# A change to a kernel

A Trainium2 kernel in raw Bass. Each change is traced through the code before it is run; then its result is given, and at the end why.

## The inputs

The reference program's inputs, by name, type and shape:

~~~text
dense_ctx: float32 [512, 16]
ids: int32 [512, 32]
tbl_0: float32 [1000, 16]
tbl_1: float32 [1250, 16]
tbl_2: float32 [1000, 16]
tbl_3: float32 [125000, 16]
tbl_4: float32 [1000, 16]
tbl_5: float32 [1000, 16]
tbl_6: float32 [125000, 16]
tbl_7: float32 [12500, 16]
tbl_8: float32 [1250, 16]
tbl_9: float32 [1000, 16]
tbl_10: float32 [12500, 16]
tbl_11: float32 [125000, 16]
tbl_12: float32 [1000, 16]
tbl_13: float32 [12500, 16]
tbl_14: float32 [12500, 16]
tbl_15: float32 [12500, 16]
tbl_16: float32 [12500, 16]
tbl_17: float32 [1250, 16]
tbl_18: float32 [1000, 16]
tbl_19: float32 [1250, 16]
tbl_20: float32 [1000, 16]
tbl_21: float32 [1250, 16]
tbl_22: float32 [125000, 16]
tbl_23: float32 [1000, 16]
tbl_24: float32 [1000, 16]
tbl_25: float32 [1000, 16]
tbl_26: float32 [1250, 16]
tbl_27: float32 [12500, 16]
tbl_28: float32 [12500, 16]
tbl_29: float32 [12500, 16]
tbl_30: float32 [1250, 16]
tbl_31: float32 [125000, 16]
W_top1: float32 [272, 512]
b_top1: float32 [512]
W_top2: float32 [512, 256]
b_top2: float32 [256]
W_top3: float32 [256, 1]
L0_rec_W0: float32 [128, 1024]
L0_rec_b0: float32 [128]
L0_rec_W1: float32 [128, 2048]
L0_rec_b1: float32 [128]
L0_rec_W2: float32 [128, 2048]
L0_rec_b2: float32 [128]
~~~

## The kernel

This version passes the check below. Parts that the changes do not touch are left out, as marked.

~~~python
from contextlib import ExitStack
from dataclasses import dataclass
import concourse.bass as bass
from concourse import mybir
P = 128
FIELDS, EMBED, BATCH = 32, 16, 512
HALF = 64
ROWS = 32
CHUNKS = BATCH // ROWS
N = ROWS * EMBED
GATHERS = FIELDS * ROWS // P
GROUP = 4
TILES = FIELDS * HALF // P
GROUPS = TILES // GROUP
ROT = FIELDS // 2
COPIES = 3
Z_SLOTS, PAIR_SLOTS, X_SLOTS = 5, 4, 4
X0_LOADS, SMALL, TOPS = GROUP + 1, 2, COPIES + 2
BUSY = 56
AHEAD = 3
F32 = mybir.dt.float32
F32R = mybir.dt.float32r
I32 = mybir.dt.int32
U32 = mybir.dt.uint32
ALU = mybir.AluOpType
ACT = mybir.ActivationFunctionType
AX = mybir.AxisListType
# ... lines 28 to 39 left out
class Step:
# ... lines 41 to 44 left out
    pairs: tuple
    def by(self, *engines):
        return [pair for pair in self.pairs if pair.by in engines]
TURN = ((1, 0), (2, 0), (1, 1), (2, 1), (0, 0), (1, 2), (1, 3), (2, 2), (2, 3))
OF = {0: 1, 1: 0, 2: -1}
FIRST = ([(1, 0, k) for k in range(GROUPS)] + [(2, 0, 0), (0, 1, 0)] + [(2, 0, k) for k in range(1, GROUPS)]
         + [(1, 1, 0), (0, 2, 0)] + [(1, 1, k) for k in range(1, GROUPS)])
SPLIT = ((1, 0, 1), (1, 1, 1), (2, 1, 1), (2, 2, 1))
AT = {(0, 0, 0): 0, (0, 0, 1): 2} | {of: GROUP + 2 * n for n, of in enumerate(SPLIT)}
def hands(layer, chunk, k):
    return tuple("pool" if chunk and (layer, k, i) in AT else "tensor" for i in range(2))
def plan():
    counts = {"group": 0, "tensor": 0, "vector": 0, "pool": 0, "split": 0}
    def step(layer, chunk, k):
        pairs = []
        for i, by in enumerate(hands(layer, chunk, k)):
            pairs.append(Pair(layer, chunk, k, i, counts["group"], by, counts[by], counts["split"]))
            counts[by] += 1
            counts["split"] += by != "tensor"
        counts["group"] += 1
        return Step(layer, chunk, k, pairs[0].group, tuple(pairs))
    start = step(0, 0, 0)
    order = FIRST + [(layer, c + OF[layer], k) for c in range(2, CHUNKS + 1) for layer, k in TURN
                     if c + OF[layer] < CHUNKS]
    return start, [step(*of) for of in order]
START, PLAN = plan()
STEPS = {(step.layer, step.chunk, step.k): step for step in PLAN} | {(0, 0, 0): START}
BY_GROUP = {step.group: step for step in STEPS.values()}
PLACE = {(step.layer, step.chunk, step.k): n for n, step in enumerate(PLAN)}
SUM01, SUM2 = 1, 4
def outputs():
    at = {(0, c): PLACE[1, c, 0] for c in range(CHUNKS)}
    at |= {(1, c): PLACE[2, c - 1, GROUPS - 1] if c >= 2 else PLACE[2, c, 0] for c in range(CHUNKS)}
    at |= {(2, c): PLACE[2, c + 1, 0] if c else PLACE[1, 1, 1] for c in range(CHUNKS - 1)}
    return at
OUTPUTS = outputs()
def behind():
    due = {n: [] for n in range(len(PLAN))}
    for n, step in enumerate(PLAN):
        for pair in step.by("vector", "pool"):
            due[min(n + 2, len(PLAN) - 1)].append(pair)
    return due
BEHIND = behind()
ORDER = list(START.pairs)
for n, step in enumerate(PLAN):
    ORDER += step.by("tensor") + BEHIND[n]
OPENS = {(pair.layer, pair.chunk): pair for pair in reversed(ORDER)}
CLOSES = {(pair.layer, pair.chunk): pair for pair in ORDER}
LAST1 = max((pair for step in PLAN for pair in step.by("pool") if step.layer < 2), key=lambda pair: pair.split)
LAST_SLOT = max((pair for step in PLAN for pair in step.by("pool") if pair.split % PAIR_SLOTS == PAIR_SLOTS - 1),
                key=lambda pair: pair.split)
assert LAST_SLOT.chunk < CHUNKS - 1 and AT[SPLIT[1]] + 2 == 2 * N // P and SPLIT[1][0] == 1
def flat(tiles):
    return tiles.rearrange("p t o -> p (t o)")
def dlrm_tower(nc, idx_in, row0_in, ident_in, sel_in, signs_in, columns_in, table, dense, w0_in, w12_in, w_top1, w_top2, out):
    with ExitStack() as ctx:
        def sb(name, shape, dt=F32):
            return ctx.enter_context(nc.sbuf_tensor(name, shape, dt))
        def psum(name):
            return ctx.enter_context(nc.psum_tensor(name, [P, N], F32))
        def sem(name):
            return ctx.enter_context(nc.semaphore(name))
        x_dram = nc.dram_tensor("x_scratch", (CHUNKS, 2 * FIELDS, N), F32, kind="Internal").ap()
        idx = sb("idx", [P, CHUNKS * GATHERS], I32)
        row0 = sb("row0", [P, CHUNKS * GATHERS], I32)
        rows_all = sb("rows_all", [P, CHUNKS * GATHERS], I32)
        ident = sb("ident", [P, P])
        signs = sb("signs", [P, 4])
        gathered = sb("gathered", [P, X_SLOTS, GATHERS, EMBED])
        x_pair = sb("x_pair", [P, 2, TILES, N])
# ... lines 115 to 124 left out
        w_low = sb("w_low", [P, GROUP + 2 * len(SPLIT), P], F32R)
        wl_high = sb("wl_high", [P, P], F32R)
        wl_parts = sb("wl_parts", [P, P], F32R)
        columns = sb("columns", [P, 11])
        bias, bt1, bt2, wt3 = columns[:, 0:3], columns[:, 3:7], columns[:, 7:9], columns[:, 9:11]
        kept01 = sb("kept01", [P, 2, N])
        kept2 = sb("kept2", [P, N])
        sum01 = sb("sum01", [P, BATCH])
        sum2 = sb("sum2", [P, BATCH])
        dense_rows = sb("dense_rows", [P, BATCH // P, COPIES, EMBED])
        dense_high = sb("dense_high", [COPIES * EMBED, BATCH], F32R)
        dense_parts = sb("dense_parts", [COPIES * EMBED, BATCH], F32R)
        result = sb("result", [1, BATCH])
        wd_high = sb("wd_high", [COPIES * EMBED, N], F32R)
        wd_parts = sb("wd_parts", [COPIES * EMBED, N], F32R)
        w0 = z[:, 2].rearrange("p t n -> p (t n)")[:, 0:(2 * GROUP + 1) * P].rearrange("p (t o) -> p t o", o=P)
        w_sym = z[:, 3].rearrange("p t n -> p (t n)")[:, 0:GROUP * P].rearrange("p (t o) -> p t o", o=P)
        x_first = x_rot[0:FIELDS, 0, :]
        sel = x_rot[0:FIELDS, 1:3].rearrange("p t n -> p (t n)")[:, 0:X0_LOADS * P].rearrange("p (t o) -> p t o", o=P)
        hid1 = x_pair[:, 0, 0:4, :]
        hid2 = x_pair[:, 0, 4:6, :]
        wt1 = x_pair[:, 0, 6:8, :]
        wt2 = flat(x_pair[:, 0, 8:10, :])
        wd = x_pair[0:COPIES * EMBED, 0, 10, :]
        wt1_high, wt1_low = z_high[:, PAIR_SLOTS - 1], z_low[:, PAIR_SLOTS - 1]
        wt2_high, wt2_low = [flat(w[:, 0:2 * N // P]) for w in (w_high, w_low)]
        sum01_high, sum01_low = zl_high[:], zl_parts[:]
        sum2_high, sum2_low = z_high[:, 0, 0], z_low[:, 0, 0]
        hid1_high, hid1_low = [parts[:, 1:3].rearrange("p s i n -> p (s i) n") for parts in (z_high, z_low)]
        acc = [psum("acc0"), psum("acc1"), psum("acc2")]
        h1 = psum("h1")
        h2 = [psum("h2_even"), psum("h2_odd")]
        x_bank = psum("x_bank")
        spare = psum("spare")
        dense_bank = spare
        banks = [[acc[0], acc[0]], [spare, acc[1]], [x_bank, acc[2]]]
        out_bank = acc[2]
        top_bank = [h1, h2[0], x_bank, spare]
# ... lines 163 to 168 left out
        dense_rounded = sem("dense_rounded")
        dense_here, dense_turned, dense_ready = sem("dense_here"), sem("dense_turned"), sem("dense_ready")
# ... lines 171 to 176 left out
        z_made, first_made = sem("z_made"), sem("first_made")
        last_made, last_high, last_parts = sem("last_made"), sem("last_high"), sem("last_parts")
        high_made, low_dve, low_pool = sem("high_made"), sem("low_dve"), sem("low_pool")
        pairs_used, direct_used = sem("pairs_used"), sem("direct_used")
        h_ready = [sem("h1_ready"), sem("h2_ready")]
        kept_out = [sem("kept0_out"), sem("kept1_out"), sem("kept2_out")]
        sum01_made, sum2_made = sem("sum01_made"), sem("sum2_made")
        top1_done, hid1_made, hid1_rounded, hid1_ready = (sem("top1_done"), sem("hid1_made"), sem("hid1_rounded"),
                                                          sem("hid1_ready"))
        top2_done, hid2_act, hid2_dve, top3_done = sem("top2_done"), sem("hid2_act"), sem("hid2_dve"), sem("top3_done")
        top_rounded, top_split, sum_rounded, sum_split = (sem("top_rounded"), sem("top_split"), sem("sum_rounded"),
                                                          sem("sum_split"))
        result_ready, out_stored = sem("result_ready"), sem("out_stored")
        def slot_of(pair):
            return pair.split % PAIR_SLOTS
        def products_of(pair):
            return z[:, pair.group % Z_SLOTS, 2 * pair.i:2 * pair.i + 2]
        def weights_of(layer, k, i):
            first = TILES * (layer - 1) + GROUP * k + 2 * i
            return w_direct[:, first:first + 2]
        def wait_made(eng, step):
            eng.wait_ge(z_made, step.group)
        def bank_of(pair):
            return banks[pair.layer][pair.chunk % 2]
        def load_half(eng, c, k, a):
            rows = x_dram[c, ROT * a + GROUP * k:ROT * a + GROUP * (k + 1), :]
            eng.dma_start(x_pair[HALF * a:HALF * (a + 1), c % 2, GROUP * k:GROUP * (k + 1), :],
                          rows.unsqueeze(0).to_broadcast([HALF, GROUP, N])).then_inc(xp_here[c % 2][k], 16)
        def store_x(eng, c):
            eng.wait_ge(gather_done[c % X_SLOTS], 16 * GATHERS * (c // X_SLOTS + 1))
            for half in range(2):
                rows = x_dram[c, half * FIELDS:(half + 1) * FIELDS, :]
                eng.dma_start(rows.rearrange("f (q n) -> (f q) n", q=GROUP),
                              gathered[:, c % X_SLOTS].rearrange("p j e -> p (j e)")).then_inc(x_stored[c % 2], 16)
        def load_x0(eng, c):
            eng.wait_ge(x_stored[c % 2], 32 * (c // 2 + 1))
            x = x_dram[c]
            eng.dma_start(x_rep[:], x[0:FIELDS].unsqueeze(1).to_broadcast([FIELDS, GROUP, N])).then_inc(x0_here, 16)
            for j in range(GROUP):
                rotated = bass.AP(x.tensor, x.offset + (1 + GROUP * j) * N, [[N, FIELDS], [N, GROUP], [1, N]])
                eng.dma_start(x_rot[:, j, :], rotated).then_inc(x0_here, 16)
        block = ctx.enter_context(nc.Block())
        @block.sync
        def _(sp):
            sp.dma_start(idx[:], idx_in).then_inc(idx_here, 16)
            sp.dma_start(row0[:], row0_in).then_inc(idx_here, 16)
            sp.dma_start(flat(w0), w0_in).then_inc(w0_here, 16)
            for layer in range(2):
                sp.dma_start(flat(w_direct[:, layer * TILES:(layer + 1) * TILES]), w12_in[layer]).then_inc(
                    w12_here[layer], 16)
            def load_pair(c, k):
                sp.wait_ge(x_stored[c % 2], 32 * (c // 2 + 1))
                for a in range(2):
                    load_half(sp, c, k, a)
            sp.wait_ge(gather_done[0], 16 * GATHERS)
            sp.dma_start(x_first, gathered[:, 0].rearrange("p j e -> p (j e)")).then_inc(first_here, 16)
            store_x(sp, 0)
            sp.wait_ge(x_stored[0], 32)
            for k in range(GROUPS):
                load_half(sp, 0, k, 0)
            store_x(sp, 1)
            sp.wait_ge(start_done, 1)
            load_x0(sp, 1)
            for k in range(GROUPS):
                load_pair(1, k)
            for step in PLAN:
                if step.layer == 1 and step.k == 0 and step.chunk + 2 < CHUNKS:
                    store_x(sp, step.chunk + 2)
                if step.layer == 0 and step.chunk + 1 < CHUNKS:
                    wait_made(sp, step)
                    sp.wait_ge(last_made, step.chunk + 1)
                    load_x0(sp, step.chunk + 1)
                if step.layer == 2 and step.chunk + 2 < CHUNKS:
                    wait_made(sp, step)
                    load_pair(step.chunk + 2, step.k)
            wait_made(sp, STEPS[1, CHUNKS - 1, GROUPS - 1])
            wait_made(sp, STEPS[2, CHUNKS - 2, GROUPS - 1])
            tops = [(wd[EMBED * i:EMBED * (i + 1)], w_top1[2 * P:, :]) for i in range(COPIES)] + [
                (wt1, w_top1[0:2 * P, :].rearrange("(k p) n -> p k n", p=P)),
                (wt2.rearrange("p (k n) -> p k n", k=4), w_top2.rearrange("(k p) n -> p k n", p=P))]
            assert len(tops) == TOPS
            for dst, src in tops:
                sp.dma_start(dst, src).then_inc(top_here, 16)
            sp.wait_ge(result_ready, 1)
            sp.dma_start(out.rearrange("b o -> o b"), result[:]).then_inc(out_stored, 16)
            sp.wait_ge(out_stored, 16)
        @block.gpsimd
        def _(pool):
            def gather(c, j):
                rows = rows_all[:, c * GATHERS + j:c * GATHERS + j + 1]
                pool.indirect_dma_start(
                    gathered[:, c % X_SLOTS, j, :], None, table,
                    bass.IndirectOffsetOnAxis(ap=rows.bitcast(U32), axis=0),
                ).then_inc(gather_done[c % X_SLOTS], 16)
            pool.wait_ge(rows_made, 1)
            for c in range(AHEAD):
                for j in range(GATHERS):
# ... lines 274 to 290 left out
        def _(dve):
# ... lines 292 to 294 left out
            nc.vector.tensor_tensor(flat(w_sym), flat(w0[:, 0:GROUP]), flat(w0[:, GROUP:2 * GROUP]),
                                    ALU.add).then_inc(sym_made, 1)
            dve.wait_ge(w_rounded, 1)
            nc.vector.tensor_tensor(flat(w_low[:, 0:GROUP]), flat(w_sym), flat(w_high[:, 0:GROUP]).bitcast(F32),
                                    ALU.subtract).then_inc(w_ready, 1)
            dve.wait_ge(small_here, 16 * SMALL)
            dve.wait_ge(w_rounded, 2)
            nc.vector.scalar_tensor_tensor(out=wl_parts[:], in0=wl_high[:].bitcast(F32), scalar=signs[:, 1:2],
                                           in1=w0[:, 2 * GROUP], op0=ALU.mult, op1=ALU.add).then_inc(w_ready, 1)
            def free_slot(step):
                if step.group < Z_SLOTS:
                    return
                before = BY_GROUP[step.group - Z_SLOTS]
                for by, left in (("tensor", direct_used), ("pool", low_pool), ("vector", low_dve)):
                    pairs = before.by(by)
                    if pairs:
                        dve.wait_ge(left, pairs[-1].count + 1)
            def products0(step):
                dve.wait_ge(x0_here, X0_LOADS * 16 * step.chunk)
                nc.vector.tensor_tensor(z[:, step.group % Z_SLOTS], x_rep[:].unsqueeze(1).to_broadcast([P, GROUP, N]),
                                        x_rot[:], ALU.mult).then_inc(z_made, 1)
            def products(step):
                chunk, k = step.chunk, step.k
                if step.layer == 1:
                    dve.wait_ge(xp_here[chunk % 2][k], 32 * (chunk // 2 + 1))
                if k == 0:
                    dve.wait_ge(h_ready[step.layer - 1], chunk + 1)
                h = h1 if step.layer == 1 else h2[chunk % 2]
                runs = ((0, 2), (2, 4)) if step is PLAN[0] else ((0, 4),)
                for first, end in runs:
                    nc.vector.tensor_tensor(z[:, step.group % Z_SLOTS, first:end],
                                            h[:].unsqueeze(1).to_broadcast([P, end - first, N]),
                                            x_pair[:, chunk % 2, GROUP * k + first:GROUP * k + end, :],
                                            ALU.mult).then_inc(z_made if end == GROUP else first_made, 1)
            def low_part(pair):
                dve.wait_ge(high_made, pair.split + 1)
                nc.vector.tensor_tensor(z_low[:, slot_of(pair)], products_of(pair),
                                        z_high[:, slot_of(pair)].bitcast(F32), ALU.subtract).then_inc(low_dve, 1)
            def square_parts(chunk):
                dve.wait_ge(last_high, chunk + 1)
                nc.vector.scalar_tensor_tensor(out=zl_parts[:], in0=zl_high[:].bitcast(F32), scalar=signs[:, 0:1],
                                               in1=zl_full[:], op0=ALU.mult, op1=ALU.add).then_inc(last_parts, 1)
            def sum_components(chunk, kept, total, ready, made):
                dve.wait_ge(ready, chunk + 1)
                nc.vector.tensor_reduce(total[:, chunk * ROWS:(chunk + 1) * ROWS],
                                        kept.rearrange("p (b e) -> p b e", b=ROWS), AX.X, ALU.add).then_inc(made, 1)
            dve.wait_ge(dense_rounded, 1)
            nc.vector.scalar_tensor_tensor(
                out=dense_parts[:], in0=dense_high[:].bitcast(F32), scalar=signs[0:COPIES * EMBED, 2:3],
                in1=dense_bank[0:COPIES * EMBED, :], op0=ALU.mult, op1=ALU.add).then_inc(dense_ready, 1)
            dve.wait_ge(first_copied, 1)
            for j in range(GROUP):
                dve.wait_ge(spread, j + 2)
                nc.vector.tensor_tensor(z[:, 0, j], x_rep[:], rot_bank[j][:], ALU.mult).then_inc(start_made, 1)
            square_parts(0)
            for n, of in enumerate(SPLIT):
                dve.wait_ge(w_rounded, 3 + n)
                nc.vector.tensor_tensor(flat(w_low[:, AT[of]:AT[of] + 2]), flat(weights_of(*of)),
                                        flat(w_high[:, AT[of]:AT[of] + 2]).bitcast(F32),
                                        ALU.subtract).then_inc(w_ready, 1)
            for n, step in enumerate(PLAN):
                free_slot(step)
                (products if step.layer else products0)(step)
                for pair in BEHIND[n]:
                    if pair.by == "vector":
                        low_part(pair)
                if step.layer == 0:
                    square_parts(step.chunk)
                for chunk in range(CHUNKS):
                    if n == PLACE[2, chunk, 0] + SUM01:
                        sum_components(chunk, kept01[:, chunk % 2], sum01, kept_out[1], sum01_made)
                    if n == PLACE[2, chunk, GROUPS - 1] + SUM2:
                        sum_components(chunk, kept2[:], sum2, kept_out[2], sum2_made)
            def split_top(rounded, count, full, high, low, done):
                dve.wait_ge(rounded, count)
                nc.vector.tensor_tensor(low, full, high.bitcast(F32), ALU.subtract).then_inc(done, 1)
            dve.wait_ge(top_rounded, 1)
            nc.vector.scalar_tensor_tensor(out=wd_parts[:], in0=wd_high[:].bitcast(F32),
                                           scalar=signs[0:COPIES * EMBED, 3:4],
                                           in1=wd, op0=ALU.mult, op1=ALU.add).then_inc(top_split, 1)
            split_top(top_rounded, 2, wt1, wt1_high, wt1_low, top_split)
            split_top(sum_rounded, 1, sum01[:], sum01_high, sum01_low, top_split)
            split_top(top_rounded, 3, wt2, wt2_high, wt2_low, top_split)
            sum_components(CHUNKS - 1, kept2[:], sum2, kept_out[2], sum2_made)
            split_top(sum_rounded, 2, sum2[:], sum2_high, sum2_low, sum_split)
            for m in range(4):
                split_top(hid1_rounded, m + 1, hid1[:, m, :], hid1_high[:, m, :], hid1_low[:, m, :], hid1_ready)
            dve.wait_ge(top2_done, 2)
            nc.vector.tensor_scalar(out=hid2[:, 1, :], in0=acc[1][:], scalar1=bt2[:, 1:2], scalar2=0.0,
                                    op0=ALU.add, op1=ALU.max).then_inc(hid2_dve, 1)
            dve.wait_ge(top3_done, 1)
            nc.vector.tensor_copy(result[:], out_bank[0:1, :]).then_inc(result_ready, 1)
        @block.scalar
        def _(act):
            act.dma_start(sel, sel_in).then_inc(sel_here, 16)
            act.dma_start(ident[:], ident_in).then_inc(ident_here, 16)
            smalls = [(signs[:], signs_in), (columns[:], columns_in)]
            assert len(smalls) == SMALL
            for dst, src in smalls:
                act.dma_start(dst, src).then_inc(small_here, 16)
            for i in range(COPIES):
                act.dma_start(dense_rows[:, :, i, :], dense.rearrange("(t p) e -> p t e", p=P)).then_inc(dense_here, 16)
            def high_part(pair):
                if pair.split >= PAIR_SLOTS:
                    act.wait_ge(pairs_used, pair.split - PAIR_SLOTS + 1)
                nc.scalar.activation(z_high[:, slot_of(pair)], products_of(pair), ACT.Copy).then_inc(high_made, 1)
            def squares(chunk):
                if chunk:
                    act.wait_ge(x0_here, X0_LOADS * 16 * chunk)
                    act.wait_ge(last_parts, chunk)
                else:
                    act.wait_ge(first_copied, 1)
                nc.scalar.activation(zl_full[:], x_rep[:], ACT.Square).then_inc(last_made, 1)
                act.wait_ge(last_made, chunk + 1)
                nc.scalar.activation(zl_high[:], zl_full[:], ACT.Copy).then_inc(last_high, 1)
            def relu(dst, bank, layer, half=None):
                rows = slice(None) if half is None else slice(HALF * half, HALF * (half + 1))
                return nc.scalar.activation(dst, bank[rows, :], ACT.Relu, bias=bias[rows, layer:layer + 1])
            def layer_out(layer, chunk):
# ... lines 414 to 417 left out
                elif closes.by == "tensor":
                    act.wait_ge(direct_used, closes.count + 1)
                else:
                    act.wait_ge(pairs_used, closes.split + 1)
                if layer == 2:
                    if chunk:
                        act.wait_ge(sum2_made, chunk)
                    relu(kept2[:], bank, 2).then_inc(kept_out[2], 1)
                    return
                if layer == 0:
                    if chunk:
                        wait_made(act, STEPS[1, chunk - 1, GROUPS - 1])
                    if chunk >= 2:
                        act.wait_ge(sum01_made, chunk - 1)
                elif chunk >= 2:
                    wait_made(act, STEPS[2, chunk - 2, GROUPS - 1])
                h = h1 if layer == 0 else h2[chunk % 2]
                relu(h[0:HALF, :], bank, layer, 1)
                relu(h[HALF:P, :], bank, layer, 1).then_inc(h_ready[layer], 1)
                relu(kept01[HALF * layer:HALF * (layer + 1), chunk % 2], bank, layer, 0).then_inc(kept_out[layer], 1)
            act.wait_ge(sym_made, 1)
            nc.scalar.activation(flat(w_high[:, 0:GROUP]), flat(w_sym), ACT.Copy).then_inc(w_rounded, 1)
            nc.scalar.activation(wl_high[:], w0[:, 2 * GROUP], ACT.Copy).then_inc(w_rounded, 1)
            act.wait_ge(dense_turned, 1)
            nc.scalar.activation(dense_high[:], dense_bank[0:COPIES * EMBED, :], ACT.Copy).then_inc(dense_rounded, 1)
            act.wait_ge(x_stored[0], 32)
            for k in range(GROUPS):
                load_half(act, 0, k, 1)
            act.wait_ge(small_here, 16 * SMALL)
            act.wait_ge(spread, 1)
            nc.scalar.activation(x_rep[:], rep_bank[:], ACT.Copy).then_inc(first_copied, 1)
            squares(0)
            for layer, k, i in SPLIT:
                at = AT[layer, k, i]
                act.wait_ge(w12_here[layer - 1], 16)
                nc.scalar.activation(flat(w_high[:, at:at + 2]), flat(weights_of(layer, k, i)),
                                     ACT.Copy).then_inc(w_rounded, 1)
            for n, step in enumerate(PLAN):
                for layer, chunk in OUTPUTS:
# ... lines 457 to 464 left out
            for high, full in ((wd_high[:], wd), (wt1_high, wt1), (wt2_high, wt2)):
                if high is wt1_high:
                    act.wait_ge(pairs_used, LAST_SLOT.split + 1)
                if high is wt2_high:
                    act.wait_ge(pairs_used, LAST1.split + 1)
                nc.scalar.activation(high, full, ACT.Copy).then_inc(top_rounded, 1)
            act.wait_ge(sum01_made, CHUNKS)
            nc.scalar.activation(sum01_high, sum01[:], ACT.Copy).then_inc(sum_rounded, 1)
            layer_out(2, CHUNKS - 1)
            act.wait_ge(sum2_made, CHUNKS)
            nc.scalar.activation(sum2_high, sum2[:], ACT.Copy).then_inc(sum_rounded, 1)
            for m in range(4):
                act.wait_ge(top1_done, m + 1)
                nc.scalar.activation(hid1[:, m, :], top_bank[m][:], ACT.Relu,
                                     bias=bt1[:, m:m + 1]).then_inc(hid1_made, 1)
                act.wait_ge(hid1_made, m + 1)
                nc.scalar.activation(hid1_high[:, m, :], hid1[:, m, :], ACT.Copy).then_inc(hid1_rounded, 1)
            act.wait_ge(top2_done, 1)
            nc.scalar.activation(hid2[:, 0, :], acc[0][:], ACT.Relu, bias=bt2[:, 0:1]).then_inc(hid2_act, 1)
        @block.tensor
        def _(pe):
            def open_bank(pair):
                used = pair.chunk if pair.layer == 0 else pair.chunk - 1
                if pair is OPENS[pair.layer, pair.chunk] and used > 0:
                    pe.wait_ge(kept_out[pair.layer], used)
            def unsplit(pair, step):
                open_bank(pair)
                if pair is OPENS[pair.layer, 0]:
                    pe.wait_ge(w12_here[pair.layer - 1], 16)
                if step is PLAN[0] and pair.i == 0:
                    pe.wait_ge(first_made, 1)
                else:
                    wait_made(pe, step)
                first = TILES * (pair.layer - 1) + GROUP * pair.k + 2 * pair.i
                for i in range(2):
                    op = nc.tensor.matmul(bank_of(pair)[:], w_direct[:, first + i], products_of(pair)[:, i],
                                          start=i == 0 and pair is OPENS[pair.layer, pair.chunk],
                                          stop=i == 1 and pair is CLOSES[pair.layer, pair.chunk])
                op.then_inc(direct_used, 1)
            def split(pair):
                open_bank(pair)
                slot, at = slot_of(pair), AT[pair.layer, pair.k, pair.i]
                if pair.split == 0:
                    pe.wait_ge(w_ready, 2 + len(SPLIT))
                pe.wait_ge(low_dve if pair.by == "vector" else low_pool, pair.count + 1)
                for part, (w, zs) in enumerate(((w_high, z_high), (w_low, z_high), (w_high, z_low))):
                    for i in range(2):
# ... lines 512 to 514 left out
                    if pair.layer == 0 and pair.i == 1 and part == 0:
                        pe.wait_ge(last_parts, pair.chunk + 1)
                        nc.tensor.matmul(acc[0][:], wl_parts[:], zl_parts[:], start=False, stop=False)
                op.then_inc(pairs_used, 1)
            def three_products(bank, w, cols, x, start, stop):
                for n, (i, j) in enumerate(((0, 0), (1, 0), (0, 1))):
                    op = nc.tensor.matmul(bank[:], w[i][:, cols], x[j], start=start and n == 0, stop=stop and n == 2)
                return op
            def spread_first():
                pe.wait_ge(sel_here, 16)
                pe.wait_ge(first_here, 16)
                for j, bank in enumerate([rep_bank, *rot_bank]):
                    nc.tensor.matmul(bank[:], sel[:, j], x_first, start=True, stop=True).then_inc(spread, 1)
            def start():
                for pair in START.pairs:
                    for i in range(2):
                        pe.wait_ge(start_made, 2 * pair.i + i + 1)
                        op = nc.tensor.matmul(acc[0][:], w_sym[:, 2 * pair.i + i], products_of(pair)[:, i],
                                              start=pair.i == i == 0, stop=False)
                    op.then_inc(direct_used, 1)
                pe.wait_ge(last_parts, 1)
                nc.tensor.matmul(acc[0][:], wl_parts[:], zl_parts[:], start=False, stop=True).then_inc(start_done, 1)
            def turn_dense():
                pe.wait_ge(dense_here, 16 * COPIES)
                for i in range(BATCH // P):
                    op = nc.tensor.transpose(dense_bank[0:COPIES * EMBED, i * P:(i + 1) * P],
                                             dense_rows[:, i].rearrange("p c e -> p (c e)"), ident[:])
                op.then_inc(dense_turned, 1)
            pe.wait_ge(ident_here, 16)
            pe.wait_ge(w_ready, 2)
            turn_dense()
            for _ in range(BUSY):
# ... lines 547 to 549 left out
            for n, step in enumerate(PLAN):
                for pair in step.by("tensor"):
                    unsplit(pair, step)
                for pair in BEHIND[n]:
                    split(pair)
            pe.wait_ge(dense_ready, 1)
            pe.wait_ge(top_split, 3)
            for m in range(4):
                nc.tensor.matmul(top_bank[m][:], wd_parts[:, m * P:(m + 1) * P], dense_parts[:], start=True, stop=False)
# ... lines 559 to 566 left out
            for k in range(4):
                pe.wait_ge(hid1_ready, k + 1)
                for m in range(2):
# ... lines 570 to 572 left out
                    if k == 3:
                        op.then_inc(top2_done, 1)
            pe.wait_ge(hid2_act, 1)
            nc.tensor.matmul(out_bank[0:1, :], wt3[:, 0:1], hid2[:, 0, :], start=True, stop=False)
            pe.wait_ge(hid2_dve, 1)
            nc.tensor.matmul(out_bank[0:1, :], wt3[:, 1:2], hid2[:, 1, :], start=False, stop=True).then_inc(top3_done, 1)
def kernel(**inputs):
    import concourse.bacc as bacc
# ... lines 581 to 588 left out
    sel = (np.arange(FIELDS)[:, None, None] == takes).astype(np.float32)
    signs = np.zeros((P, 4), np.float32)
    signs[1::GROUP, 0] = -1.0
    signs[2::GROUP, 1] = -1.0
    signs[2 * EMBED:COPIES * EMBED, 2] = -1.0
    signs[1 * EMBED:2 * EMBED, 3] = -1.0
    arrays = {
        "idx": lay(np.asarray(inputs["ids"])),
        "row0": lay(np.broadcast_to(first, (BATCH, FIELDS))),
        "ident": np.eye(P, dtype=np.float32),
        "sel": sel,
        "signs": signs,
        "table": np.concatenate(tables, axis=0),
        "dense_ctx": np.asarray(inputs["dense_ctx"]),
    }
    w0 = np.asarray(inputs["L0_rec_W0"]).reshape(P, FIELDS, FIELDS)
    f = np.arange(FIELDS)[:, None, None]
# ... lines 606 to 611 left out
    for i in (1, 2):
        w = np.asarray(inputs[f"L0_rec_W{i}"]).reshape(P, 2, TILES, HALF)
        arrays[f"W{i}"] = w.transpose(1, 3, 2, 0).reshape(P, -1)
    for name in ("W_top1", "W_top2"):
        arrays[name] = np.asarray(inputs[name])
    per_row = [inputs[name] for name in ("L0_rec_b0", "L0_rec_b1", "L0_rec_b2", "b_top1", "b_top2", "W_top3")]
    arrays["columns"] = np.concatenate([np.asarray(a).reshape(-1, P) for a in per_row], axis=0).T
    arrays = {f"in_{name}": np.ascontiguousarray(a) for name, a in arrays.items()}
    nc = bacc.Bacc("TRN2", target_bir_lowering=False, num_devices=1)
    ap = {name[3:]: nc.dram_tensor(name, a.shape, mybir.dt.from_np(a.dtype), kind="ExternalInput").ap()
          for name, a in arrays.items()}
    out = nc.dram_tensor("out", (BATCH, 1), F32, kind="ExternalOutput").ap()
    dlrm_tower(nc, ap["idx"], ap["row0"], ap["ident"], ap["sel"], ap["signs"], ap["columns"], ap["table"], ap["dense_ctx"],
               ap["W0"], [ap["W1"], ap["W2"]], ap["W_top1"], ap["W_top2"], out)
    return run_bass_kernel_spmd(nc, [arrays], core_ids=[0]).results[0]["out"]
~~~

## The check

Each version is built for the chip and then run in the instruction-level simulator with its race detector on. The run must end, and the outputs must be finite and agree with the reference within bounds. A version can fail by a data race, a semaphore race, a deadlock, NaN or inf, wrong values, a read of memory that it has not written, or a refusal by the build. The simulator fills memory that was never written with NaN and refuses most reads of bytes that still belong to an earlier tile. The race detector takes semaphore waits and drains, with what follows from them, as order. Queue order serves between TensorE's matmuls and transposes, except in the row-tile case below; on another engine it does not order a compute instruction's write after an earlier compute instruction's read, whatever the distance. It also counts as data races, when nothing orders them, two engines on one PSUM bank and 32-partition quadrant, reads included; two matmuls from different row tiles of one tiling mode into one bank and quadrant; and two Pool instructions in which different Q7 cores both read or both write the same 16 partitions, the cores being counted from each operand's start partition. A wait on an engine's compute instruction covers its earlier compute instructions. Most reads of SBUF or PSUM bytes last written under another tensor's name are refused, padding included.

## Change 1, to the kernel above

~~~diff
--- before.py
+++ after.py
@@ -14,9 +14,10 @@
 GROUPS = TILES // GROUP
 ROT = FIELDS // 2
 COPIES = 3
+DENSE = EMBED + 1
 Z_SLOTS, PAIR_SLOTS, X_SLOTS = 5, 4, 4
 X0_LOADS, SMALL, TOPS = GROUP + 1, 2, COPIES + 2
-BUSY = 56
+BUSY = 28
 AHEAD = 3
 F32 = mybir.dt.float32
 F32R = mybir.dt.float32r
@@ -47,12 +48,13 @@
         return [pair for pair in self.pairs if pair.by in engines]
 TURN = ((1, 0), (2, 0), (1, 1), (2, 1), (0, 0), (1, 2), (1, 3), (2, 2), (2, 3))
 OF = {0: 1, 1: 0, 2: -1}
-FIRST = ([(1, 0, k) for k in range(GROUPS)] + [(2, 0, 0), (0, 1, 0)] + [(2, 0, k) for k in range(1, GROUPS)]
+FIRST = ([(1, 0, k) for k in range(GROUPS)] + [(2, 0, 0), (2, 0, 1), (0, 1, 0), (2, 0, 2), (2, 0, 3)]
          + [(1, 1, 0), (0, 2, 0)] + [(1, 1, k) for k in range(1, GROUPS)])
 SPLIT = ((1, 0, 1), (1, 1, 1), (2, 1, 1), (2, 2, 1))
 AT = {(0, 0, 0): 0, (0, 0, 1): 2} | {of: GROUP + 2 * n for n, of in enumerate(SPLIT)}
 def hands(layer, chunk, k):
-    return tuple("pool" if chunk and (layer, k, i) in AT else "tensor" for i in range(2))
+    low = "vector" if (layer, chunk) == (2, CHUNKS - 1) else "pool"
+    return tuple(low if chunk and (layer, k, i) in AT else "tensor" for i in range(2))
 def plan():
     counts = {"group": 0, "tensor": 0, "vector": 0, "pool": 0, "split": 0}
     def step(layer, chunk, k):
@@ -82,9 +84,16 @@
     due = {n: [] for n in range(len(PLAN))}
     for n, step in enumerate(PLAN):
         for pair in step.by("vector", "pool"):
-            due[min(n + 2, len(PLAN) - 1)].append(pair)
+            due[min(n + (1 if (pair.layer, pair.chunk) == (0, 1) else 2), len(PLAN) - 1)].append(pair)
     return due
-BEHIND = behind()
+def lows():
+    due = {n: [] for n in range(len(PLAN))}
+    for n, step in enumerate(PLAN):
+        for pair in step.by("vector"):
+            due[min(n + 1, len(PLAN) - 1)].append(pair)
+    return due
+BEHIND, LOWS = behind(), lows()
+HALVED = (STEPS[1, 0, 0], STEPS[2, 0, 0])
 ORDER = list(START.pairs)
 for n, step in enumerate(PLAN):
     ORDER += step.by("tensor") + BEHIND[n]
@@ -96,7 +105,7 @@
 assert LAST_SLOT.chunk < CHUNKS - 1 and AT[SPLIT[1]] + 2 == 2 * N // P and SPLIT[1][0] == 1
 def flat(tiles):
     return tiles.rearrange("p t o -> p (t o)")
-def dlrm_tower(nc, idx_in, row0_in, ident_in, sel_in, signs_in, columns_in, table, dense, w0_in, w12_in, w_top1, w_top2, out):
+def dlrm_tower(nc, idx_in, row0_in, ident_in, sel_in, signs_in, columns_in, table, dense, w0_in, w12_in, w_dense, w_top1, w_top2, out):
     with ExitStack() as ctx:
         def sb(name, shape, dt=F32):
             return ctx.enter_context(nc.sbuf_tensor(name, shape, dt))
@@ -125,27 +134,26 @@
         w_low = sb("w_low", [P, GROUP + 2 * len(SPLIT), P], F32R)
         wl_high = sb("wl_high", [P, P], F32R)
         wl_parts = sb("wl_parts", [P, P], F32R)
-        columns = sb("columns", [P, 11])
-        bias, bt1, bt2, wt3 = columns[:, 0:3], columns[:, 3:7], columns[:, 7:9], columns[:, 9:11]
+        columns = sb("columns", [P, 7])
+        bias, bt2, wt3 = columns[:, 0:3], columns[:, 3:5], columns[:, 5:7]
         kept01 = sb("kept01", [P, 2, N])
         kept2 = sb("kept2", [P, N])
         sum01 = sb("sum01", [P, BATCH])
         sum2 = sb("sum2", [P, BATCH])
-        dense_rows = sb("dense_rows", [P, BATCH // P, COPIES, EMBED])
-        dense_high = sb("dense_high", [COPIES * EMBED, BATCH], F32R)
-        dense_parts = sb("dense_parts", [COPIES * EMBED, BATCH], F32R)
+        dense_rows = sb("dense_rows", [P, BATCH // P, COPIES, DENSE])
+        dense_high = sb("dense_high", [COPIES * DENSE, BATCH], F32R)
+        dense_parts = sb("dense_parts", [COPIES * DENSE, BATCH], F32R)
         result = sb("result", [1, BATCH])
-        wd_high = sb("wd_high", [COPIES * EMBED, N], F32R)
-        wd_parts = sb("wd_parts", [COPIES * EMBED, N], F32R)
+        wd_high = sb("wd_high", [COPIES * DENSE, N], F32R)
+        wd_parts = sb("wd_parts", [COPIES * DENSE, N], F32R)
         w0 = z[:, 2].rearrange("p t n -> p (t n)")[:, 0:(2 * GROUP + 1) * P].rearrange("p (t o) -> p t o", o=P)
         w_sym = z[:, 3].rearrange("p t n -> p (t n)")[:, 0:GROUP * P].rearrange("p (t o) -> p t o", o=P)
         x_first = x_rot[0:FIELDS, 0, :]
         sel = x_rot[0:FIELDS, 1:3].rearrange("p t n -> p (t n)")[:, 0:X0_LOADS * P].rearrange("p (t o) -> p t o", o=P)
-        hid1 = x_pair[:, 0, 0:4, :]
         hid2 = x_pair[:, 0, 4:6, :]
         wt1 = x_pair[:, 0, 6:8, :]
         wt2 = flat(x_pair[:, 0, 8:10, :])
-        wd = x_pair[0:COPIES * EMBED, 0, 10, :]
+        wd = x_pair[0:COPIES * DENSE, 0, 10, :]
         wt1_high, wt1_low = z_high[:, PAIR_SLOTS - 1], z_low[:, PAIR_SLOTS - 1]
         wt2_high, wt2_low = [flat(w[:, 0:2 * N // P]) for w in (w_high, w_low)]
         sum01_high, sum01_low = zl_high[:], zl_parts[:]
@@ -178,11 +186,10 @@
         last_made, last_high, last_parts = sem("last_made"), sem("last_high"), sem("last_parts")
         high_made, low_dve, low_pool = sem("high_made"), sem("low_dve"), sem("low_pool")
         pairs_used, direct_used = sem("pairs_used"), sem("direct_used")
-        h_ready = [sem("h1_ready"), sem("h2_ready")]
+        h_ready, h_first = [sem("h1_ready"), sem("h2_ready")], sem("h_first")
         kept_out = [sem("kept0_out"), sem("kept1_out"), sem("kept2_out")]
         sum01_made, sum2_made = sem("sum01_made"), sem("sum2_made")
-        top1_done, hid1_made, hid1_rounded, hid1_ready = (sem("top1_done"), sem("hid1_made"), sem("hid1_rounded"),
-                                                          sem("hid1_ready"))
+        top1_done, hid1_rounded, hid1_ready = sem("top1_done"), sem("hid1_rounded"), sem("hid1_ready")
         top2_done, hid2_act, hid2_dve, top3_done = sem("top2_done"), sem("hid2_act"), sem("hid2_dve"), sem("top3_done")
         top_rounded, top_split, sum_rounded, sum_split = (sem("top_rounded"), sem("top_split"), sem("sum_rounded"),
                                                           sem("sum_split"))
@@ -232,17 +239,25 @@
             sp.dma_start(x_first, gathered[:, 0].rearrange("p j e -> p (j e)")).then_inc(first_here, 16)
             store_x(sp, 0)
             sp.wait_ge(x_stored[0], 32)
-            for k in range(GROUPS):
+            for k in range(2):
                 load_half(sp, 0, k, 0)
             store_x(sp, 1)
+            for k in range(2, GROUPS):
+                load_pair(0, k)
             sp.wait_ge(start_done, 1)
             load_x0(sp, 1)
-            for k in range(GROUPS):
+            store_x(sp, 2)
+            for k in range(2):
+                load_pair(1, k)
+            wait_made(sp, STEPS[0, 1, 0])
+            sp.wait_ge(last_made, 2)
+            load_x0(sp, 2)
+            for k in range(2, GROUPS):
                 load_pair(1, k)
             for step in PLAN:
-                if step.layer == 1 and step.k == 0 and step.chunk + 2 < CHUNKS:
+                if step.layer == 1 and step.k == 0 and 1 <= step.chunk < CHUNKS - 2:
                     store_x(sp, step.chunk + 2)
-                if step.layer == 0 and step.chunk + 1 < CHUNKS:
+                if step.layer == 0 and 2 <= step.chunk < CHUNKS - 1:
                     wait_made(sp, step)
                     sp.wait_ge(last_made, step.chunk + 1)
                     load_x0(sp, step.chunk + 1)
@@ -251,8 +266,8 @@
                     load_pair(step.chunk + 2, step.k)
             wait_made(sp, STEPS[1, CHUNKS - 1, GROUPS - 1])
             wait_made(sp, STEPS[2, CHUNKS - 2, GROUPS - 1])
-            tops = [(wd[EMBED * i:EMBED * (i + 1)], w_top1[2 * P:, :]) for i in range(COPIES)] + [
-                (wt1, w_top1[0:2 * P, :].rearrange("(k p) n -> p k n", p=P)),
+            tops = [(wd[DENSE * i:DENSE * (i + 1)], w_dense) for i in range(COPIES)] + [
+                (wt1, w_top1.rearrange("(k p) n -> p k n", p=P)),
                 (wt2.rearrange("p (k n) -> p k n", k=4), w_top2.rearrange("(k p) n -> p k n", p=P))]
             assert len(tops) == TOPS
             for dst, src in tops:
@@ -313,14 +328,25 @@
                 dve.wait_ge(x0_here, X0_LOADS * 16 * step.chunk)
                 nc.vector.tensor_tensor(z[:, step.group % Z_SLOTS], x_rep[:].unsqueeze(1).to_broadcast([P, GROUP, N]),
                                         x_rot[:], ALU.mult).then_inc(z_made, 1)
+            def first_relu(layer):
+                if layer == 0:
+                    dve.wait_ge(start_done, 1)
+                else:
+                    dve.wait_ge(direct_used, CLOSES[layer, 0].count + 1)
+                h, bank = (h1, h2[0])[layer], banks[layer][0]
+                nc.vector.tensor_scalar(out=h[HALF:P, :], in0=bank[HALF:P, :], scalar1=bias[HALF:P, layer:layer + 1],
+                                        scalar2=0.0, op0=ALU.add, op1=ALU.max).then_inc(h_first, 1)
+                dve.wait_ge(h_first, layer + 1)
             def products(step):
                 chunk, k = step.chunk, step.k
                 if step.layer == 1:
                     dve.wait_ge(xp_here[chunk % 2][k], 32 * (chunk // 2 + 1))
+                if k == 0 and chunk == 0:
+                    first_relu(step.layer - 1)
                 if k == 0:
                     dve.wait_ge(h_ready[step.layer - 1], chunk + 1)
                 h = h1 if step.layer == 1 else h2[chunk % 2]
-                runs = ((0, 2), (2, 4)) if step is PLAN[0] else ((0, 4),)
+                runs = ((0, 2), (2, 4)) if step in HALVED else ((0, 4),)
                 for first, end in runs:
                     nc.vector.tensor_tensor(z[:, step.group % Z_SLOTS, first:end],
                                             h[:].unsqueeze(1).to_broadcast([P, end - first, N]),
@@ -340,8 +366,8 @@
                                         kept.rearrange("p (b e) -> p b e", b=ROWS), AX.X, ALU.add).then_inc(made, 1)
             dve.wait_ge(dense_rounded, 1)
             nc.vector.scalar_tensor_tensor(
-                out=dense_parts[:], in0=dense_high[:].bitcast(F32), scalar=signs[0:COPIES * EMBED, 2:3],
-                in1=dense_bank[0:COPIES * EMBED, :], op0=ALU.mult, op1=ALU.add).then_inc(dense_ready, 1)
+                out=dense_parts[:], in0=dense_high[:].bitcast(F32), scalar=signs[0:COPIES * DENSE, 2:3],
+                in1=dense_bank[0:COPIES * DENSE, :], op0=ALU.mult, op1=ALU.add).then_inc(dense_ready, 1)
             dve.wait_ge(first_copied, 1)
             for j in range(GROUP):
                 dve.wait_ge(spread, j + 2)
@@ -355,9 +381,8 @@
             for n, step in enumerate(PLAN):
                 free_slot(step)
                 (products if step.layer else products0)(step)
-                for pair in BEHIND[n]:
-                    if pair.by == "vector":
-                        low_part(pair)
+                for pair in LOWS[n]:
+                    low_part(pair)
                 if step.layer == 0:
                     square_parts(step.chunk)
                 for chunk in range(CHUNKS):
@@ -370,7 +395,7 @@
                 nc.vector.tensor_tensor(low, full, high.bitcast(F32), ALU.subtract).then_inc(done, 1)
             dve.wait_ge(top_rounded, 1)
             nc.vector.scalar_tensor_tensor(out=wd_parts[:], in0=wd_high[:].bitcast(F32),
-                                           scalar=signs[0:COPIES * EMBED, 3:4],
+                                           scalar=signs[0:COPIES * DENSE, 3:4],
                                            in1=wd, op0=ALU.mult, op1=ALU.add).then_inc(top_split, 1)
             split_top(top_rounded, 2, wt1, wt1_high, wt1_low, top_split)
             split_top(sum_rounded, 1, sum01[:], sum01_high, sum01_low, top_split)
@@ -378,7 +403,10 @@
             sum_components(CHUNKS - 1, kept2[:], sum2, kept_out[2], sum2_made)
             split_top(sum_rounded, 2, sum2[:], sum2_high, sum2_low, sum_split)
             for m in range(4):
-                split_top(hid1_rounded, m + 1, hid1[:, m, :], hid1_high[:, m, :], hid1_low[:, m, :], hid1_ready)
+                dve.wait_ge(hid1_rounded, m + 1)
+                nc.vector.scalar_tensor_tensor(out=hid1_low[:, m, :], in0=top_bank[m][:], scalar=0.0,
+                                               in1=hid1_high[:, m, :].bitcast(F32), op0=ALU.max,
+                                               op1=ALU.subtract).then_inc(hid1_ready, 1)
             dve.wait_ge(top2_done, 2)
             nc.vector.tensor_scalar(out=hid2[:, 1, :], in0=acc[1][:], scalar1=bt2[:, 1:2], scalar2=0.0,
                                     op0=ALU.add, op1=ALU.max).then_inc(hid2_dve, 1)
@@ -432,16 +460,19 @@
                 elif chunk >= 2:
                     wait_made(act, STEPS[2, chunk - 2, GROUPS - 1])
                 h = h1 if layer == 0 else h2[chunk % 2]
-                relu(h[0:HALF, :], bank, layer, 1)
-                relu(h[HALF:P, :], bank, layer, 1).then_inc(h_ready[layer], 1)
+                if chunk:
+                    relu(h[0:HALF, :], bank, layer, 1)
+                    relu(h[HALF:P, :], bank, layer, 1).then_inc(h_ready[layer], 1)
+                else:
+                    relu(h[0:HALF, :], bank, layer, 1).then_inc(h_ready[layer], 1)
                 relu(kept01[HALF * layer:HALF * (layer + 1), chunk % 2], bank, layer, 0).then_inc(kept_out[layer], 1)
             act.wait_ge(sym_made, 1)
             nc.scalar.activation(flat(w_high[:, 0:GROUP]), flat(w_sym), ACT.Copy).then_inc(w_rounded, 1)
             nc.scalar.activation(wl_high[:], w0[:, 2 * GROUP], ACT.Copy).then_inc(w_rounded, 1)
             act.wait_ge(dense_turned, 1)
-            nc.scalar.activation(dense_high[:], dense_bank[0:COPIES * EMBED, :], ACT.Copy).then_inc(dense_rounded, 1)
+            nc.scalar.activation(dense_high[:], dense_bank[0:COPIES * DENSE, :], ACT.Copy).then_inc(dense_rounded, 1)
             act.wait_ge(x_stored[0], 32)
-            for k in range(GROUPS):
+            for k in range(2):
                 load_half(act, 0, k, 1)
             act.wait_ge(small_here, 16 * SMALL)
             act.wait_ge(spread, 1)
@@ -475,10 +506,7 @@
             nc.scalar.activation(sum2_high, sum2[:], ACT.Copy).then_inc(sum_rounded, 1)
             for m in range(4):
                 act.wait_ge(top1_done, m + 1)
-                nc.scalar.activation(hid1[:, m, :], top_bank[m][:], ACT.Relu,
-                                     bias=bt1[:, m:m + 1]).then_inc(hid1_made, 1)
-                act.wait_ge(hid1_made, m + 1)
-                nc.scalar.activation(hid1_high[:, m, :], hid1[:, m, :], ACT.Copy).then_inc(hid1_rounded, 1)
+                nc.scalar.activation(hid1_high[:, m, :], top_bank[m][:], ACT.Relu).then_inc(hid1_rounded, 1)
             act.wait_ge(top2_done, 1)
             nc.scalar.activation(hid2[:, 0, :], acc[0][:], ACT.Relu, bias=bt2[:, 0:1]).then_inc(hid2_act, 1)
         @block.tensor
@@ -491,8 +519,8 @@
                 open_bank(pair)
                 if pair is OPENS[pair.layer, 0]:
                     pe.wait_ge(w12_here[pair.layer - 1], 16)
-                if step is PLAN[0] and pair.i == 0:
-                    pe.wait_ge(first_made, 1)
+                if step in HALVED and pair.i == 0:
+                    pe.wait_ge(first_made, HALVED.index(step) + 1)
                 else:
                     wait_made(pe, step)
                 first = TILES * (pair.layer - 1) + GROUP * pair.k + 2 * pair.i
@@ -537,7 +565,7 @@
             def turn_dense():
                 pe.wait_ge(dense_here, 16 * COPIES)
                 for i in range(BATCH // P):
-                    op = nc.tensor.transpose(dense_bank[0:COPIES * EMBED, i * P:(i + 1) * P],
+                    op = nc.tensor.transpose(dense_bank[0:COPIES * DENSE, i * P:(i + 1) * P],
                                              dense_rows[:, i].rearrange("p c e -> p (c e)"), ident[:])
                 op.then_inc(dense_turned, 1)
             pe.wait_ge(ident_here, 16)
@@ -590,8 +618,8 @@
     signs = np.zeros((P, 4), np.float32)
     signs[1::GROUP, 0] = -1.0
     signs[2::GROUP, 1] = -1.0
-    signs[2 * EMBED:COPIES * EMBED, 2] = -1.0
-    signs[1 * EMBED:2 * EMBED, 3] = -1.0
+    signs[2 * DENSE:COPIES * DENSE, 2] = -1.0
+    signs[1 * DENSE:2 * DENSE, 3] = -1.0
     arrays = {
         "idx": lay(np.asarray(inputs["ids"])),
         "row0": lay(np.broadcast_to(first, (BATCH, FIELDS))),
@@ -599,7 +627,7 @@
         "sel": sel,
         "signs": signs,
         "table": np.concatenate(tables, axis=0),
-        "dense_ctx": np.asarray(inputs["dense_ctx"]),
+        "dense": np.concatenate([np.asarray(inputs["dense_ctx"]), np.ones((BATCH, 1), np.float32)], axis=1),
     }
     w0 = np.asarray(inputs["L0_rec_W0"]).reshape(P, FIELDS, FIELDS)
     f = np.arange(FIELDS)[:, None, None]
@@ -612,15 +640,16 @@
     for i in (1, 2):
         w = np.asarray(inputs[f"L0_rec_W{i}"]).reshape(P, 2, TILES, HALF)
         arrays[f"W{i}"] = w.transpose(1, 3, 2, 0).reshape(P, -1)
-    for name in ("W_top1", "W_top2"):
-        arrays[name] = np.asarray(inputs[name])
-    per_row = [inputs[name] for name in ("L0_rec_b0", "L0_rec_b1", "L0_rec_b2", "b_top1", "b_top2", "W_top3")]
+    w_top1 = np.asarray(inputs["W_top1"])
+    arrays["W_dense"] = np.concatenate([w_top1[2 * P:], np.asarray(inputs["b_top1"])[None]], axis=0)
+    arrays["W_top1"], arrays["W_top2"] = w_top1[0:2 * P], np.asarray(inputs["W_top2"])
+    per_row = [inputs[name] for name in ("L0_rec_b0", "L0_rec_b1", "L0_rec_b2", "b_top2", "W_top3")]
     arrays["columns"] = np.concatenate([np.asarray(a).reshape(-1, P) for a in per_row], axis=0).T
     arrays = {f"in_{name}": np.ascontiguousarray(a) for name, a in arrays.items()}
     nc = bacc.Bacc("TRN2", target_bir_lowering=False, num_devices=1)
     ap = {name[3:]: nc.dram_tensor(name, a.shape, mybir.dt.from_np(a.dtype), kind="ExternalInput").ap()
           for name, a in arrays.items()}
     out = nc.dram_tensor("out", (BATCH, 1), F32, kind="ExternalOutput").ap()
-    dlrm_tower(nc, ap["idx"], ap["row0"], ap["ident"], ap["sel"], ap["signs"], ap["columns"], ap["table"], ap["dense_ctx"],
-               ap["W0"], [ap["W1"], ap["W2"]], ap["W_top1"], ap["W_top2"], out)
+    dlrm_tower(nc, ap["idx"], ap["row0"], ap["ident"], ap["sel"], ap["signs"], ap["columns"], ap["table"], ap["dense"],
+               ap["W0"], [ap["W1"], ap["W2"]], ap["W_dense"], ap["W_top1"], ap["W_top2"], out)
     return run_bass_kernel_spmd(nc, [arrays], core_ids=[0]).results[0]["out"]
~~~

### Trace

**Step 1. Inventory.**
- Constants: DENSE = 17 and BUSY 56→28.
- FIRST moves (0,1,0) behind (2,0,1). `hands` gives "vector" to layer 2, chunk 15.
- `behind` puts (0,1) pairs at n+1. LOWS and HALVED are new.
- `columns` has 7 columns. `dense_high`, `dense_parts`, `wd_high`, `wd_parts` and `wd` use 51 partitions. `hid1` is dropped.
- Semaphores: `h_first` is new and `hid1_made` is gone.
- sync: the chunk 0 halves are split differently. store_x(2), load_x0(2) and load_pair(1,2..3) move.
- vector: `first_relu` is new and writes the upper half of h. Products of both HALVED steps run in halves, low parts follow LOWS, and hid1_low is read from PSUM.
- scalar: layer_out for chunk 0 writes only h[0:64], k = 2,3 half loads are gone, and the hid1 activation is a single one.
- tensor: `first_made` waits are indexed by HALVED, and the transpose writes 51 rows.
- host: signs, ones column, W_dense and argument order.

**Step 2. Numbers of the new plan.** FIRST gives n=0..3 for (1,0,k), 4 and 5 for (2,0,0) and (2,0,1), 6 for (0,1,0), 7 and 8 for (2,0,2) and (2,0,3), 9 for (1,1,0), 10 for (0,2,0), 11..13 for (1,1,1..3). The group is n+1. Each step raises z_made once, because the first half of a HALVED step raises first_made. After step n, z_made equals its group. PE waits first_made 1 for n=0 and 2 for n=4, which matches `HALVED.index(step) + 1`.

**Step 3. Consumption order of split pairs.** (0,1) has splits 0,1 at n=6, due at 7. (1,1,0) has split 2 due at 11, (0,2) has 3,4 due at 12, and (1,1,1) has 5 due at 13. The order stays by split, so pairs_used counts remain right. `last_parts` ≥ 2 for the (0,1) squares comes from square_parts(1) right after n=6, before PE reaches BEHIND[7].

**Step 4. Tail with vector low parts.** PLAN has 14+117+8+4 = 143 steps. (2,15,1) is n=140 with split 88, and (2,15,2) is n=141 with split 89. LOWS places them at 141 and 142; both are in BEHIND[142]. Their high parts need pairs_used 85 and 86, that is, splits 84 and 85, from n=131 and 133, due at 133 and 135. PE can reach those without these low parts. `low_dve` waits are 1 and 2, matching counts 0 and 1. LAST_SLOT is split 87, chunk 14, handled by "pool", so the assert holds. The scalar loop that issues the high parts and the Pool loop are left out, so their placement stays open.

**Step 5. Sync queue.** Can moved loads overwrite live data or block?
- Halves for k = 0,1 come from sp and act; load_pair(0,2..3) gives both halves, so xp_here[0][k] reaches 32 for each k.
- store_x(2) raises x_stored[0] from 32 to 64 only after `sp.wait_ge(x_stored[0], 32)`.
- load_x0(2) overwrites x_rep and x_rot. Their chunk 1 readers are products0, covered by z_made ≥ 7, and squares(1), covered by last_made ≥ 2. Both waits stand in front.
- z_made 7 needs load_x0(1) and xp_here[0], issued earlier. load_pair(1,2..3) is first needed at n=12, so no printed cycle arises.
- In the loop, load_x0(3) comes at (0,2,0); chunk 1 is skipped exactly once.

**Step 6. First outputs: who touches which PSUM rows?** VectorE at n=0 runs `dve.wait_ge(xp_here...)`, then first_relu(0): `dve.wait_ge(start_done, 1)` and a tensor_scalar with `in0=bank[HALF:P, :]`, where banks[0][0] is acc[0]. It reads acc[0], partitions 64..127, quadrants 2 and 3, and writes h1[64:128].

ScalarE in layer_out(0,0) runs `relu(h[0:HALF, :], bank, layer, 1)`. With half=1 the rows are 64..127, so it also reads acc[0] quadrants 2 and 3, and writes h1[0:64]. The h1 writes lie in different quadrants. The source reads share a bank and quadrants.

**Step 7. Does anything order these two reads?**
- VectorE before ScalarE: VectorE's first signal after the read is `h_first`, and its only printed wait is `dve.wait_ge(h_first, layer + 1)` on VectorE itself. Next it waits h_ready[0] ≥ 1, which ScalarE raises with the contested read. The following first_made and z_made come after that wait. ScalarE therefore cannot wait on those before its read without a hang, and the lines left out are not altered while `h_first` is new.
- ScalarE before VectorE: VectorE waits xp_here[0][0], start_done, last_high and w_rounded before first_relu. The half loads precede, start_done is PE's, and w_rounded ends with the SPLIT copies ahead of the ScalarE loop. The h_ready wait comes after the VectorE read.

The Trainium skill's PSUM page states that ScalarE and VectorE on the same bank and 32-partition quadrant collide, reads against reads included, and calls for semaphore guards by bank × quadrant. In the old version VectorE never read acc[0] here; it read h1 only after h_ready.

ScalarE's second access, relu into kept01, reads acc[0][0:64], quadrants 0 and 1, and is clear of VectorE's rows.

**Step 8. Second instance.** first_relu(1) reads banks[1][0] = spare, rows 64..127, after direct_used reaches the closing count of (1,0). ScalarE's layer_out(1,0) reads the same rows of spare into h2[0][0:64]. The h_ready[1] wait again follows the VectorE read, so the same gap appears at n=4.

**Step 9. The top layers.** Does the new hid1_low read collide as well? ScalarE reads top_bank[m] into hid1_high and raises hid1_rounded. VectorE waits for m+1 before reading that bank, while ScalarE moves on to another bank. Here the order is complete. The product includes the bias through the ones row: 3×17 = 51 contraction rows, wd copies at 0, 17 and 34, signs set at 34..50 and 17..33. Relu high plus (max(x,0) − high) gives the same hidden value. VectorE has one PSUM tensor input there, the other being SBUF, which is legal.

**Step 10. Columns.** Three biases, two for b_top2, and two for W_top3 make 7, matching the slices 0:3, 3:5, 5:7. VectorE has waited small_here before it reads `bias`. first_relu operands start at partition 64 throughout.

**Step 11. Weighing.** The plan, counts, sync loads and top layers close on printed lines. The unordered VectorE and ScalarE reads of acc[0] rows 64..127 do not close. They exist on every schedule as a missing order, and occur at the first PLAN step, before the same gap on spare. The values themselves would come out right, so the race detector should be what stops this version: a PSUM bank conflict between the two engines is forecast.

Verdict before the run: it fails with a data race (chance of passing: 5 in 100).

### Result

The version failed with a data race.

~~~text
PsumBankConflict: PSUM bank conflict (core 0): Activation READ(acc0) and the earlier DVE READ(acc0) both use PSUM bank 0, partitions 64-95, and nothing orders them: the earlier instruction is DVE instruction #15 and engine Activation is only synchronized with DVE instructions through #10.
Prior Instruction I-1091 : DVE TensorScalarPtr wait:S[start_done]>=1 out=[dt.float32@h1_set+32768:[[512, 64], [1, 512]]] in=[dt.float32@acc0_set+32768:[[512, 64], [1, 512]], dt.float32@columns_set+448:[[7, 64], [1, 1]], 0] op0=AluOpType.add reverse0=False op1=AluOpType.max reverse1=False apply_transpose=False is_tensor_scalar_addr=False is_scalar_tensor_tensor=False is_tensor_tensor_scan=False negate_second_output=False  update:S[h_first]++1
Current Instruction I-1701 : ACT Activation wait:S[start_done]>=1 out=[dt.float32@h1_set:[[512, 64], [1, 512]]] in=[dt.float32@acc0_set+32768:[[512, 64], [1, 512]], dt.float32@columns_set+448:[[7, 64], [1, 1]], 1, 0] func=ActivationFunctionType.Relu  update:S[h1_ready]++1
~~~

## Trying a fix

Steps 6 and 7 found this: DVE I-1091 and Activation I-1701 both read acc0, partitions 64-95, behind `start_done` alone. Step 8 shows the twin on spare. ScalarE must wait `h_first` at `layer + 1`; a VectorE wait for `h_ready` would deny its early start.

~~~diff
--- before.py
+++ after.py
@@ -465,4 +465,5 @@
                     relu(h[HALF:P, :], bank, layer, 1).then_inc(h_ready[layer], 1)
                 else:
+                    act.wait_ge(h_first, layer + 1)
                     relu(h[0:HALF, :], bank, layer, 1).then_inc(h_ready[layer], 1)
                 relu(kept01[HALF * layer:HALF * (layer + 1), chunk % 2], bank, layer, 0).then_inc(kept_out[layer], 1)
~~~

The wait orders VectorE's read of acc[0], then of spare, before ScalarE's. `kept_out` follows it on ScalarE, so PE's reuse of either bank is covered too. `first_relu` runs before VectorE waits for the matching `h_ready`, so no printed cycle arises, and `h_first` reaches 2 only after 1 has been waited for. The main risk is the left-out ScalarE loop placing high parts badly for the new plan, or another fault hidden so far. Chance of passing: 83 in 100.

The patched version passed the check.

The run confirms that one wait on `h_first` orders the two reads and that no further fault the check can find was hidden; the patched version was not run on a chip. The patch cures the fault, and the same line with `layer + 1` covers the reads of spare. It gives up the overlap of the two reads, and ScalarE's chunk 0 read into `kept01`, in other quadrants, waits too.

## Why change 1 failed

The deciding rule, in the check's text and on the Trainium skill's PSUM page, is that two engines on one bank and 32-partition quadrant conflict, reads against reads included. Before the change ScalarE alone read these rows here, and VectorE read h only behind `h_ready`. That page measured an error status and mostly wrong data for colliding reads. On a chip the results can go wrong whenever the two reads overlap; this kernel was not run on one.

The trace in hindsight. Step 7 decided it, by testing both directions of order; step 6 named the exact reads. Step 11 is false as to a chip: "The values themselves would come out right". Its claim that the plan and the top layers "close on printed lines" is also too strong, since parts of the ScalarE, Pool and PE code for them are left out. Step 4's placement of the high parts and Pool work, and part of step 7, rested on left-out lines; the message's `start_done` wait settles the latter. The counts hold on recounting: 143 steps, splits 88 and 89, 51 rows, 7 columns. The patched version keeps the reordered loads, LOWS, the halved products and the `hid1_low` read, so those doubts are closed for the simulator. The second gap, in step 8, was not reported; the same patched line orders it.

To carry over. When part of a PSUM evacuation moves to a second engine, list each engine's source rows by bank and 32-partition quadrant, not only the destinations, and, where the two engines share one, find the wait that orders the two reads. Two waits on the same producer do not order them.
